# A change to a kernel

A Trainium2 kernel in raw Bass. Each change is traced through the code before it is run; then its result is given, and at the end why.

## The inputs

From the reference program:

~~~python
kernel_name = 'mk_seq_preln_d4_jaxref_r8_9a0b2e'
~~~

The reference program's inputs, by name, type and shape:

~~~text
L0_attn_x: float32 [4, 512, 128]
L0_attn_in_proj_w: float32 [2176, 128]
L0_attn_conv_w: float32 [1024, 1, 4]
L0_attn_conv_b: float32 [1024]
L0_attn_A_param: float32 [16, 64, 64]
L0_attn_ln_w: float32 [1024]
L0_attn_ln_b: float32 [1024]
L0_attn_out_proj_w: float32 [128, 1024]
L0_ffn_W_r: float32 [128, 128]
L0_ffn_W_k: float32 [128, 128]
L0_ffn_W_v: float32 [128, 128]
L0_ffn_mu_r: float32 [128]
L0_ffn_mu_k: float32 [128]
L1_attn_ln_g: float32 [128]
L1_attn_ln_b: float32 [128]
L1_attn_W_in: float32 [128, 512]
L1_attn_conv_w: float32 [256, 1, 4]
L1_attn_conv_b: float32 [256]
L1_attn_W_xproj: float32 [256, 40]
L1_attn_W_dt: float32 [8, 256]
L1_attn_b_dt: float32 [256]
L1_attn_A_log: float32 [256, 16]
L1_attn_D: float32 [256]
L1_attn_W_out: float32 [256, 128]
L1_ffn_Wr: float32 [8, 128]
L1_ffn_W1: float32 [8, 128, 512]
L1_ffn_b1: float32 [8, 512]
L1_ffn_W2: float32 [8, 512, 128]
L1_ffn_b2: float32 [8, 128]
L2_attn_qkv_w: float32 [384, 128]
L2_attn_proj_w: float32 [128, 128]
L2_attn_alpha_log: float32 [16]
L2_attn_beta_log: float32 [16]
L2_ffn_w1_w: float32 [512, 128]
L2_ffn_w1_s: float32 [512]
L2_ffn_w2_w: float32 [512, 128]
L2_ffn_w2_s: float32 [512]
L2_ffn_h1_w: float32 [512, 512]
L2_ffn_h1_s: float32 [512]
L2_ffn_h2_w: float32 [512, 512]
L2_ffn_h2_s: float32 [512]
L2_ffn_w3_w: float32 [128, 512]
L2_ffn_w3_s: float32 [128]
L3_attn_W_in: float32 [128, 512]
L3_attn_W_A: float32 [256, 16]
L3_attn_W_B: float32 [256, 16]
L3_attn_W_C: float32 [256, 16]
L3_attn_W_out: float32 [256, 128]
L3_attn_norm_w: float32 [256]
L3_ffn_Wg: float32 [128, 8]
L3_ffn_w_gate: float32 [8, 128, 512]
L3_ffn_b_gate: float32 [8, 512]
L3_ffn_w_up: float32 [8, 128, 512]
L3_ffn_b_up: float32 [8, 512]
L3_ffn_w_down: float32 [8, 512, 128]
L3_ffn_b_down: float32 [8, 128]
~~~

## The kernel

This version passes the check below. Parts that the changes do not touch are left out, as marked.

~~~python
from contextlib import ExitStack
import concourse.bass as bass
from concourse import mybir
F32 = mybir.dt.float32
F32R = mybir.dt.float32r
BF16 = mybir.dt.bfloat16
U32 = mybir.dt.uint32
I32 = mybir.dt.int32
ALU = mybir.AluOpType
ACT = mybir.ActivationFunctionType
AX = mybir.AxisListType
P = 128
T = 512
NC = T // P
NS = 2
NB = 4
ROUNDS = NB // NS
PAD = 3
NE = 8
PAIR = 2
NBLK = PAIR * 2 * T // P + NE - 1
NGRP = (NBLK + 3) // 4
# ... lines 23 to 39 left out
for _k, _w in WCOLS:
    WOFF[_k] = (_n, _w)
    _n += _w
WTOT = _n
# ... lines 44 to 50 stand in the diff
    POFF[_k] = (_n, _w)
    _n += _w
PTOT = _n
CCOLS = [("ident", P), ("tri", T), ("iota8", NE), ("blocks", NBLK + 1), ("limits", PAIR * NC), ("pick", 32),
         ("pos", T), ("m_ref", REF + 64), ("mod128", P), ("mod64", P)]
# ... lines 56 to 66 left out
NMT = 1280
RING = 4
SPARE = 2
EW = (1024 + 4 + P, 1536 + 8 + P)
# ... lines 71 to 76 stand in the diff
PLAYS = [[(k, r) for r in range(ROUNDS) for k in (*FRONT, 3, *BACK)] + [(7, 0)],
# ... lines 78 to 83 stand in the diff
    return (blocks_of(m, i) + 3) // 4
def visits(m, i, own=True):
    play = PLAYS[i % NS]
    upto = play.index((7 if m else 3, i // NS)) + own
    return [(int(k == 7), r * NS + i % NS) for k, r in play[:upto] if k in (3, 7)]
def stores(m, i, half, own=True):
    return sum((groups_of(*v) + 1 - half) // 2 for v in visits(m, i, own))
RUNS = {
# ... lines 92 to 112 left out
    "dve": [
# ... lines 114 to 119 left out
        1, 3, 1, 7, 2, 1, 2, 1, 1, 4, 1, 1, 1, 1, 1, 2, 4, 1, 2, 1, 1, 1, 1, 2, 10, 1, 1, 2, 2, 1, 1, 1, 2,
        1, 1, 1, 2, 2, 1, 3, 13, 1, 3, 1, 3, 1, 4, 1, 5, 1, 3, 1, 3, 1, 4, 1, 5, 1, 3, 1, 2, 1, 15, 1, 5, 1,
        5, 1, 5, 1, 3, 1, 1, 1, 1, 6, 2, 2, 1, 4, 1, 2, 2, 17, 3, 2, 1, 1, 4, 1, 2, 1, 2, 1, 2, 1, 39, 3, 3,
        2, 1, 19, 1, 1, 1, 2, 1, 4, 2, 4, 1, 2, 1, 6, 1, 2, 1, 1, 3, 3, 1, 1, 2, 2, 1, 2, 4, 3, 3, 2, 2, 1,
# ... lines 124 to 133 stand in the diff
    def __init__(self, sems, base, total, before):
        self.sems, self.base, self.total, self.before = sems, base, total, before
    def __getitem__(self, i):
        return self.sems[i % NS]
    def at(self, i, k):
        return self.before(i) + self.base + (self.total[i % NS] if k == -1 else k + 1)
# ... lines 140 to 145 stand in the diff
                        for label in sp_order(int(layer == 7), k) + ["out"] * (PAIR * (layer == 7))]
              for k in range(NS)]
    met = [0] * NS
    order = []
    for k in turns("sp"):
        if met[k] < len(labels[k]):
            label = labels[k][met[k]]
            if label and label[2][0] == "w":
                order.append((label[0], label[1], int(label[2][1:])))
        met[k] += 1
    return order
def ring_plan():
    order, held, used, plan = expert_loads(), [None] * (RING + SPARE), [0] * (RING + SPARE), {}
    place = {load: k for k, load in enumerate(order)}
    for load in order:
        slots = range(RING + SPARE * load[0])
        slot = min(slots, key=lambda k: -1 if held[k] is None else place[held[k]])
        used[slot] += 1
# ... lines 164 to 170 stand in the diff
    def sem(name):
        return ctx.enter_context(nc.semaphore(name))
    with ctx:
        W = sb("weights", [P, WTOT])
        PR = sb("params", [P, PTOT])
        CN = sb("consts", [P, COFF["pos"][0]])
# ... lines 177 to 179 left out
        ring = sb("expert_ring", [P, RING, EW[1]])
# ... lines 181 to 185 left out
        MT = [sb(f"mt{s}", [P, NMT]) for s in range(NS)] * ROUNDS
        KEY = [sb(f"key{s}", [P, NKEY]) for s in range(NS)] * ROUNDS
# ... lines 188 to 192 left out
        UP = [sb(f"up{s}", [P, 2, PAD + T]) for s in range(NS)] * ROUNDS
        CV = [sb(f"cv{s}", [P, 2, T]) for s in range(NS)] * ROUNDS
# ... lines 195 to 207 left out
        nhalf = sb("nhalf", [P, PAIR * NC])
        ones = sb("ones", [P, 1])
        sc = sb("setup_cols", [P, 17])
        stat = [sb(f"stat{s}", [P, PAIR * NC, 2, 6]) for s in range(NS)] * ROUNDS
        mv = [sb(f"mv{s}", [P, PAIR * NC, 2]) for s in range(NS)] * ROUNDS
        ve = [sb(f"ve{s}", [P, PAIR * NC]) for s in range(NS)] * ROUNDS
        rstd = [sb(f"rstd{s}", [P, PAIR * NC]) for s in range(NS)] * ROUNDS
# ... lines 215 to 221 left out
        YS = [MT[s][:, 0:2 * T].rearrange("p (g n) -> p g n", g=2) for s in range(NB)]
        SG = [KEY[s][:, 0:2 * T].rearrange("p (g n) -> p g n", g=2) for s in range(NB)]
        YG = [[UP[s][:, :, PAD:PAD + T], YS[s]] for s in range(NB)]
        def small(s, at, n, rows=P):
            return KEY[s][0:rows, 2 * T + at:2 * T + at + n]
        def early(s, at, n, rows=P):
            return KEY[s][0:rows, at:at + n]
        class Routing:
            def __init__(self, m, s):
                self.n = c2 = members(m, s) * NC
                self.blocks = nb = blocks_of(m, s)
                self.oneh = small(s, 0, 16 * c2).rearrange("p (r c e) -> p r c e", r=2, c=c2)
                self.top = small(s, 128, 8 * c2).rearrange("p (c n) -> p c n", c=c2)
                self.shifted = small(s, 192, 8 * c2).rearrange("p (c n) -> p c n", c=c2)
                self.mass = small(s, 256, 2 * c2).rearrange("p (k c) -> p k c", k=2)
                self.posu = small(s, 272, 2 * c2).bitcast(U32)
                self.place = early(s, 0, 16 * c2).rearrange("p (r c e) -> p r c e", r=2, c=c2)
                self.cnt = early(s, 128, 8 * c2).rearrange("p (e c) -> p e c", e=NE)
                self.posf = early(s, 224, 2 * c2)
# ... lines 241 to 251 stand in the diff
        wsem = [sem(f"in_w{i}") for i in range(4)]
        setup_dve = sem("setup_dve")
        setup_act = sem("setup_act")
        setup_pe = sem("setup_pe")
        known = sem("known")
        go = {e: sem(f"go_{e}") for e in ("pe", "act", "dve", "pool")}
        general_ended = sem("general_ended")
        stored = sem("stored")
        x_in = [sem(f"x_in{i}") for i in range(NB)]
        ring_in = [sem(f"ring_in{i}") for i in range(RING + SPARE)]
        expert_out = [sem(f"expert_out_stream{s}") for s in range(NS)]
        scattered = [sem(f"scattered{s}") for s in range(NS)] * ROUNDS
        gathered = [[[sem(f"gathered{s}_{h}_{r}") for r in range(2)] for h in range(PAIR)] for s in range(NS)] * ROUNDS
        xg_in = [[sem(f"xg_in{s}_{g}") for g in range(NGRP)] for s in range(NS)] * ROUNDS
# ... lines 266 to 271 stand in the diff
        stage_sems = {(e, n, s): sem(f"{e}_stage{n}_stream{s}")
                      for e, m in (("pe", 9), ("act", 7), ("dve", 9), ("pool", 4)) for n in range(m) for s in range(NS)}
        raised = {}
        now = [-1]
        nth = {}
# ... lines 277 to 280 left out
        def S(engine, *total):
# ... lines 282 to 286 left out
            def before(i):
# ... lines 288 to 290 left out
                return sum(raised.get((engine, n, l), (0,) * NS)[i % NS] for l, _ in play[:play.index((layer, i // NS))])
            return Signal([stage_sems[engine, n, s] for s in range(NS)], 0, total, before)
# ... lines 293 to 354 left out
        class Moe:
            def __init__(self, gated):
                layer_begins()
                m = int(gated)
                each = [members(m, s) for s in range(NS)]
# ... lines 360 to 374 left out
                self.pos = S("dve", 1)
                self.h = S("dve", *[n * m for n in blocks])
                self.y = Signal(expert_out, 0, blocks, lambda i: sum(blocks_of(*v) for v in visits(m, i, False)))
# ... lines 378 to 429 left out
        def pr(name, j=0, n=1):
            o, _ = POFF[name]
            return PR[:, o + j:o + j + n]
        def cn(name, rows=P):
            o, width = COFF[name]
            kept, staged = COFF["pos"][0], COFF["m_ref"][0]
            return CN[0:rows, o:o + width] if o < kept else SETUP[0:rows, o - staged:o - staged + width]
# ... lines 437 to 443 left out
            return PS[:, 4 * (s % NS) + k, :]
        def bank4(s, k):
            return PS[:, 4 * (s % NS) + k, :].rearrange("p (c n) -> p c n", c=NC)
        def expert_bank(m, s, r, b):
# ... lines 448 to 453 stand in the diff
        STREAMS = range(NS)
        def whole(programs, s):
            for layer, r in PLAYS[s]:
                if layer in programs:
# ... lines 458 to 465 left out
        def first_block_general(eng, name, program, own=None):
            eng.wait_ge(zeroed, 64)
            in_general[0] = True
            for r in range(ROUNDS):
                if own:
                    own[0] = 0
                for s in STREAMS:
                    for _ in program(r * NS + s):
                        pass
                if name != "pool":
# ... lines 476 to 478 left out
                    continue
# ... lines 480 to 490 left out
        def _(sp):
            sp.dma_start(BIG1[1][:, 0, :], a_d).then_inc(in_sem["a"], 16)
            sp.dma_start(PR[:], p_d).then_inc(in_sem["p"], 16)
            kept, staged = COFF["pos"][0], COFF["m_ref"][0]
            sp.dma_start(CN[:], c_d[:, 0:kept]).then_inc(in_sem["c"], 16)
            for i in STREAMS:
                sp.dma_start(X[i][:], x_d[i]).then_inc(x_in[i], 16)
            sp.dma_start(SETUP[0:N0, 0:CTOT - staged], c_d[0:N0, staged:CTOT]).then_inc(in_sem["tables"], 16)
            sp.dma_start(W[:, cuts[0]:cuts[1]], w_d[:, cuts[0]:cuts[1]]).then_inc(wsem[0], 16)
            sp.wait_ge(wsem[0], 16)
            sp.dma_start(rden[:], c_d[:, kept:staged]).then_inc(in_sem["pos"], 16)
            sp.dma_start(R8[:], r8_d).then_inc(in_sem["r8"], 16)
            sp.dma_start(STAGE, sel_d[:, 0:2 * NB0 * P]).then_inc(in_sem["selr"], 16)
            sp.wait_ge(setup_pool, 1)
            for k in STREAMS:
                flat = xs_d[k].rearrange("(p b) n -> p (b n)", p=P)
# ... lines 507 to 512 stand in the diff
                def layer(s):
                    g = moe[m]
                    xs = xs_d[s % NS].rearrange("(b p) n -> p b n", p=P)
                    ys = ys_d[s % NS].rearrange("(b p) n -> p b n", p=P)
                    for label in sp_order(m, s):
                        n = int(label[1:])
                        yield
                        if label[0] == "w":
                            slot, _, previous = plan[m, s, n]
                            if n == 0:
                                sp.wait_ge(g.eb[s], g.eb.at(s, 0))
                            e = sp.value_load(whoi[s][0:1, n:n + 1], min_val=0, max_val=NE - 1)
                            if previous:
                                pm, pi, pb = previous
                                sp.wait_ge(moe[pm].y[pi], moe[pm].y.at(pi, pb))
                            elif slot >= RING:
                                for i in range(NB - NS, NB):
                                    sp.wait_ge(x_done[1][i], x_done[1].at(i, 0))
# ... lines 531 to 536 stand in the diff
                                sp.wait_ge(scattered[s], 2 * NC * 16 * sum(members(*v) for v in visits(m, s)))
                            elif n >= 4:
                                sp.wait_ge(g.tr[s], g.tr.at(s, n - 4))
                            sp.dma_start(XG[s][:, n % 4, 0:blocks * P].rearrange("p (b n) -> p b n", b=blocks),
                                         xs[:, 4 * n:4 * n + blocks]).then_inc(xg_in[s][n], 16)
                        else:
                            sp.wait_ge(g.y[s], g.y.at(s, 4 * n + blocks - 1))
                            sp.dma_start(ys[:, 4 * n:4 * n + blocks],
                                         YS[s][:, n % 2, 0:blocks * P].rearrange("p (b n) -> p b n", b=blocks))\
# ... lines 546 to 551 stand in the diff
            walk("sp", {3: moe_loads(0), 7: moe_loads(1)})
            sp.wait_ge(stored, 16 * NB)
        @block.gpsimd
        def _(pool):
# ... lines 556 to 598 left out
            def experts(m):
                def layer(s):
                    g = moe[m]
                    yield from ln(g.n, s, members(m, s))
                    posu = routing[m][s].posu
                    xh = (XH[s], XH2[s])
                    for h in range(members(m, s)):
                        for r in range(2):
                            for c in range(NC):
                                j = r * routing[m][s].n + h * NC + c
                                yield
                                if h == r == c == 0:
                                    pool.wait_ge(g.pos[s], g.pos.at(s, 0))
# ... lines 612 to 617 stand in the diff
                                j = r * routing[m][s].n + h * NC + c
                                yield
                                if h == r == c == 0:
                                    for half in range(2):
                                        pool.wait_ge(ys_out[s][half], 16 * stores(m, s, half))
                                pool.indirect_dma_start(YG[s][h][:, r, c * P:(c + 1) * P], None,
                                                        ys_d[s % NS][0:blocks_of(m, s) * P],
                                                        bass.IndirectOffsetOnAxis(ap=posu[:, j:j + 1], axis=0))\
                                    .then_inc(gathered[s][h][r], 16)
# ... lines 627 to 638 left out
        def _(act):
            own = [0]
            def step(ins):
                own[0] += 1
                ins.then_inc(act_own, 1)
                act.wait_ge(act_own, own[0])
            def setup():
                act.wait_ge(in_sem["p"], 16)
                act.activation(sc[0:N0, 0:1], pr("a0")[0:N0], ACT.Exp).then_inc(setup_act, 1)
                act.activation(nega[:, :], pr("alog", 0, 32), ACT.Exp).then_inc(setup_act, 1)
                act.activation(sc[:, 2:3], pr("alpha"), ACT.Exp).then_inc(setup_act, 1)
                act.activation(sc[:, 3:4], pr("beta"), ACT.Exp).then_inc(setup_act, 1)
# ... lines 651 to 658 left out
            def later_weights():
                act.wait_ge(wsem[0], 16)
                for i in (1, 2, 3):
                    act.dma_start(W[:, cuts[i]:cuts[i + 1]], w_d[:, cuts[i]:cuts[i + 1]]).then_inc(wsem[i], 16)
                act.dma_start(SEL[:], sel_d[:, 2 * NB0 * P:]).then_inc(in_sem["sel"], 16)
            def turned(n, s, gain=None, k=0, read=None):
# ... lines 665 to 668 left out
                if gain:
                    act.activation(XT[s][:, PAD:PAD + T], bank(s, 3), ACT.Identity, bias=pr("b1g"),
                                   scale=pr("g1")).then_inc(n.xT[s], 1)
                else:
                    act.activation(XT[s][:, PAD:PAD + T], bank(s, 3), ACT.Copy).then_inc(n.xT[s], 1)
            def state_space(general):
                def conv_block(s, b):
# ... lines 676 to 681 left out
                    if b >= 1:
# ... lines 683 to 687 left out
                        elif j == 0:
# ... lines 689 to 695 left out
                def inputs_general(s):
# ... lines 697 to 699 left out
                    act.dma_start(decay, a_d).then_inc(g_dma, 16)
# ... lines 701 to 712 left out
                def layer(s):
# ... lines 714 to 729 left out
                    for j in range(8):
# ... lines 731 to 734 left out
                        act.activation(BIG2[s][:, j % 4, :], bank(s, j % 2), ACT.Identity, bias=pr("lnb", j),
                                       scale=pr("lnw", j)).then_inc(l0_yn[s], 1)
# ... lines 737 to 745 left out
            def mamba(s):
# ... lines 747 to 762 left out
                for j in range(2):
                    yield
                    act.wait_ge(m_dt[s], m_dt.at(s, j))
                    act.activation(CV[s][:, j, :], bank(s, 2 + j), ACT.Abs, bias=pr("b_dt", j))
                    last = act.activation(UP[s][:, j, PAD:PAD + T], bank(s, 2 + j), ACT.Relu, bias=pr("b_dt", j))
# ... lines 768 to 785 left out
            def route(g, s):
                yield
                act.wait_ge(g.sh[s], g.sh.at(s, 0))
                chances = routing[moe.index(g)][s].shifted
# ... lines 790 to 800 left out
            def experts(m):
                def layer(s):
                    g = moe[m]
                    yield from turned(g.n, s)
                    if members(m, s) == PAIR:
# ... lines 806 to 809 left out
                    for b in range(blocks_of(m, s)):
# ... lines 811 to 818 left out
                        elif b >= 4:
# ... lines 820 to 844 left out
            def ternary(s):
                yield from turned(n5, s)
                for j in range(4):
# ... lines 848 to 851 left out
                    act.activation(CV[s][:, j % 2, :], bank(s, j % 2), ACT.Silu, scale=pr("w1_s", j))\
                        .then_inc(t_sa[s], 1)
                for p, g, src, dst in ((t_p1, t_g1, "h1_s", 4), (t_p2, t_g2, "h2_s", 0)):
                    for j in range(4):
# ... lines 856 to 859 left out
                        act.activation(BIG1[s][:, dst + j, :], bank(s, j), ACT.Gelu, scale=pr(src, j)).then_inc(g[s], 1)
            def last_scan(s):
# ... lines 862 to 895 left out
                for j in range(2):
                    yield
                    act.wait_ge(s_y[s], s_y.at(s, j))
                    act.activation(BIG1[s][:, 2 + j, :], bank(s, j), ACT.Identity, scale=pr("normw", j))
                    act.activation(BIG1[s][:, 4 + j, :], bank(s, j), ACT.Square).then_inc(s_yt[s], 1)
            setup()
            act.wait_ge(known, 3)
            alike = act.value_load(flag[0:1, 0:1], min_val=0, max_val=1)
            with act.If(alike == 0):
                first_block_general(act, "act", state_space(True), own)
# ... lines 906 to 911 stand in the diff
            def step(ins):
                own[0] += 1
                ins.then_inc(dve_own, 1)
                dve.wait_ge(dve_own, own[0])
            def setup():
# ... lines 917 to 940 left out
                dve.tensor_scalar(factored[:, :], bank(0, 2)[:, 0:1], float(N0), None, ALU.is_equal)
# ... lines 942 to 951 left out
            def late_setup():
                yield
                dve.tensor_scalar(omu[:, 0:2], pr("mu_r", 0, 2), -1.0, 1.0, ALU.mult, ALU.add)
                dve.tensor_scalar(nega[:, :], nega[:, :], -1.0, None, ALU.mult)
                dve.wait_ge(setup_act, 5)
                step(dve.tensor_scalar(sc[:, 6:8], sc[:, 4:6], EPS6, None, ALU.add))
                step(dve.tensor_tensor(sc[:, 8:9], sc[:, 6:7], sc[:, 7:8], ALU.mult))
                step(dve.tensor_scalar(sc[:, 9:10], sc[:, 8:9], 8.0 ** 0.5, None, ALU.mult))
                dve.wait_ge(in_sem["pos"], 16)
# ... lines 961 to 970 left out
            def variance(s, parts, done, eps, chunks=NC):
# ... lines 972 to 974 left out
                dve.tensor_scalar(ve[s][:, 0:chunks], mv[s][:, 0:chunks, 1], eps, None, ALU.add).then_inc(done[s], 1)
            def norm(n, s, *pairs):
                for h, (src, dst) in enumerate(pairs):
# ... lines 978 to 980 left out
                variance(s, 1, n.var, LN_EPS, len(pairs) * NC)
                yield
                dve.wait_ge(n.rs[s], n.rs.at(s, 0))
                for h, (src, dst) in enumerate(pairs):
# ... lines 985 to 989 left out
            def after_previous(layer, s):
                at = PLAYS[s % NS].index((layer, s // NS))
                if at and not in_general[0]:
                    before, r = PLAYS[s % NS][at - 1]
                    dve.wait_ge(x_done[before][s], x_done[before].at(r * NS + s % NS, -1))
# ... lines 995 to 1000 left out
            def pair_norm(layer, s):
# ... lines 1002 to 1004 left out
                yield from norm(norms[layer], s, *both[0:members(layer // 4, s)])
            def conv(s, j, wcol, bcol):
                u, v = UP[s], CV[s]
                step(dve.tensor_scalar(v[:, j, :], u[:, j, PAD:PAD + T], pr(*wcol(3)), pr(*bcol), ALU.mult, ALU.add))
                step(dve.scalar_tensor_tensor(v[:, j, :], u[:, j, 2:2 + T], pr(*wcol(2)), v[:, j, :], ALU.mult, ALU.add))
                step(dve.scalar_tensor_tensor(v[:, j, :], u[:, j, 1:1 + T], pr(*wcol(1)), v[:, j, :], ALU.mult, ALU.add))
                return dve.scalar_tensor_tensor(v[:, j, :], u[:, j, 0:T], pr(*wcol(0)), v[:, j, :], ALU.mult, ALU.add)
# ... lines 1012 to 1018 left out
            def add_x(s, src, done=None):
                ins = dve.tensor_tensor(X[s][:, :, :], X[s][:, :, :], src, ALU.add)
# ... lines 1021 to 1024 left out
            def state_space(general):
# ... lines 1026 to 1038 left out
                def scan_general(s):
                    decay, rows, y, h = KEY[1], KEY[0], CV[s][:, 1, :], BIG2[s]
                    dve.sem_inc(l0_mt[s], 4)
                    dve.wait_ge(l0_xc[s], l0_xc.at(s, 7))
                    for j in range(NB0):
                        dve.wait_ge(l0_up[s], l0_up.at(s, j))
                        for t in (3, 2, 1, 0):
                            if t == 3:
                                dve.tensor_scalar(CV[s][:, 0, :], UP[s][:, 0, PAD:PAD + T], pr("conv0_w", 4 * j + 3),
                                                  pr("conv0_b", j), ALU.mult, ALU.add)
                            else:
                                dve.scalar_tensor_tensor(CV[s][:, 0, :], UP[s][:, 0, t:t + T], pr("conv0_w", 4 * j + t),
                                                         CV[s][:, 0, :], ALU.mult, ALU.add)
# ... lines 1052 to 1055 left out
                        with dve.Fori(0, N0) as n:
                            dve.tensor_scalar(rows[0:N0, 0:T], BT[s][:, :], ident[0:N0, bass.ds(n, 1)], None, ALU.mult)
                            dve.tensor_scalar(rows[0:N0, T:2 * T], Q128[s][:, :], ident[0:N0, bass.ds(n, 1)], None, ALU.mult)
# ... lines 1059 to 1062 left out
                            dve.tensor_tensor_scan(h[:, 1, :], decay[:, bass.ds(n + j * N0, 1)].broadcast_to([P, T]),
                                                   h[:, 0, :], 0.0, ALU.mult, ALU.add)
# ... lines 1065 to 1067 left out
                            dve.tensor_tensor(y, y, h[:, 2, :], ALU.add)
# ... lines 1069 to 1078 left out
                def layer(s):
# ... lines 1080 to 1110 left out
                    for h in range(2):
                        yield
                        dve.wait_ge(l0_o[s], l0_o.at(s, h))
                        if general:
                            last = dve.tensor_tensor(X[s][:, :, :], X[s][:, :, :], bank4(s, 2 + h), ALU.add)
                        else:
                            last = dve.scalar_tensor_tensor(X[s][:, :, :], bank4(s, 2 + h), factored[:, 0:1], X[s][:, :, :],
                                                            ALU.mult, ALU.add)
# ... lines 1119 to 1123 left out
            def feed_forward(s):
# ... lines 1125 to 1130 left out
                dve.scalar_tensor_tensor(b[:, 1, :], now, pr("mu_k"), b[:, 3, :], ALU.mult, ALU.add).then_inc(f0_mix[s], 1)
                dve.scalar_tensor_tensor(b[:, 0, :], now, pr("mu_r"), b[:, 2, :], ALU.mult, ALU.add).then_inc(f0_mix[s], 1)
# ... lines 1133 to 1138 left out
                step(dve.scalar_tensor_tensor(b[:, 7, :], b[:, 6, :], 1.0, bank(s, 2), ALU.add, ALU.mult))
                dve.scalar_tensor_tensor(X[s][:, :, :], b[:, 7, :].rearrange("p (c n) -> p c n", c=NC), 0.5, X[s][:, :, :],
                                         ALU.mult, ALU.add).then_inc(x_done[1][s], 1)
            def mamba(s):
# ... lines 1143 to 1150 left out
                dve.tensor_scalar(ve[s][:, NC:2 * NC], mv[s][:, 0:NC, 1], 1.0 + LN_EPS, LN_EPS * LN_EPS, ALU.mult,
                                  ALU.add).then_inc(n2.var[s], 1)
                dve.tensor_scalar(ve[s][:, 0:NC], mv[s][:, 0:NC, 1], LN_EPS, None, ALU.add).then_inc(n2o.var[s], 1)
# ... lines 1154 to 1174 left out
                for j in range(2):
                    yield
                    dve.wait_ge(m_sp[s], m_sp.at(s, j))
                    step(dve.tensor_tensor(BIG1[s][:, j, :], CV[s][:, j, :], UP[s][:, j, PAD:PAD + T], ALU.add))
                    dve.tensor_tensor(BIG1[s][:, 2 + j, :], BIG1[s][:, j, :], BIG1[s][:, 4 + j, :], ALU.mult)\
                        .then_inc(m_mix[s], 1)
                for n in range(NM):
# ... lines 1182 to 1186 left out
                    for j in range(2):
# ... lines 1188 to 1191 left out
                        dve.tensor_tensor_scan(UP[s][:, j, PAD:PAD + T], CV[s][:, j, :], BIG2[s][:, j, :], 0.0,
                                               ALU.mult, ALU.add).then_inc(m_scan[s], 1)
# ... lines 1194 to 1202 left out
                for j in range(2):
                    step(dve.scalar_tensor_tensor(BIG2[s][:, j, :], BIG1[s][:, 4 + j, :], pr("dm", j), bank(s, j),
                                                  ALU.mult, ALU.add))
# ... lines 1206 to 1212 left out
            def route(m, s):
                g, v = moe[m], routing[m][s]
                c2, nb = v.n, v.blocks
                for h in range(members(m, s)):
# ... lines 1217 to 1226 left out
                step(dve.tensor_tensor(v.oneh,
                                       cn("iota8").unsqueeze(1).unsqueeze(1).broadcast_to([P, 2, c2, NE]),
                                       v.topf[:, :, 0:2].rearrange("p c r -> p r c").unsqueeze(3)
                                       .broadcast_to([P, 2, c2, NE]), ALU.is_equal))
                dve.tensor_tensor(v.chosen, v.oneh[:, 0], v.oneh[:, 1], ALU.add).then_inc(g.mk[s], 1)
                dve.tensor_tensor(v.shifted, v.top, v.top[:, :, 0:1].broadcast_to([P, c2, NE]), ALU.subtract)\
# ... lines 1233 to 1235 left out
                ranks = bank(s, 0)[:, 0:c2 * NE].rearrange("p (c e) -> p c e", c=c2)
                counts = bank(s, 0)[:, c2 * NE:(c2 + 1) * NE]
                used, ends, first = spans[s][:, 0, :], spans[s][:, 1, :], spans[s][:, 2, :]
                step(dve.tensor_tensor(v.cnt, counts.unsqueeze(2).broadcast_to([P, NE, c2]),
                                       cn("limits")[:, 0:c2].unsqueeze(1).broadcast_to([P, NE, c2]), ALU.is_gt))
                step(dve.tensor_reduce(used, v.cnt, AX.X, ALU.add))
                step(dve.tensor_tensor_scan(ends, ones[:, 0:1].broadcast_to([P, NE]), used, 0.0, ALU.mult, ALU.add))
# ... lines 1243 to 1245 left out
                dve.tensor_reduce(whof[s][:, 0:nb], v.past, AX.X, ALU.add)
                step(dve.tensor_scalar(first, first, float(P), -1.0, ALU.mult, ALU.add))
                dve.tensor_scalar(whoi[s][:, 0:nb], whof[s][:, 0:nb], NE - 1.0, None, ALU.min).then_inc(g.eb[s], 1)
                step(dve.tensor_tensor(v.place[:, 0], ranks, first.unsqueeze(1).broadcast_to([P, c2, NE]), ALU.add))
                dve.tensor_tensor(v.place[:, 1], v.place[:, 0], v.oneh[:, 1], ALU.mult)
# ... lines 1251 to 1256 stand in the diff
                step(dve.reciprocal(v.mass[:, 1, :], v.mass[:, 0, :]))
                step(dve.tensor_tensor(v.top[:, :, 0:2], v.shifted[:, :, 0:2],
                                       v.mass[:, 1, :].unsqueeze(2).broadcast_to([P, c2, 2]), ALU.mult))
            def result(m, s, b):
                g = moe[m]
# ... lines 1262 to 1268 stand in the diff
                    .then_inc(g.y[s], 1)
            def gated_sum(m, s):
                for h in range(members(m, s)):
# ... lines 1272 to 1278 stand in the diff
                        if r == 0:
                            step(last)
                        else:
                            last.then_inc(x_done[7 if m else 3][s], 1)
# ... lines 1283 to 1288 left out
            def experts_silu(s):
# ... lines 1290 to 1292 left out
                for b in range(NBLK):
# ... lines 1294 to 1299 left out
                    for k in range(4):
                        cols = slice(k * P, (k + 1) * P)
                        last = dve.scalar_tensor_tensor(HID[s][:, b % 4, cols], expert_bank(1, s, 1, b)[:, cols],
                                                        bias[:, k:k + 1],
                                                        SG[s][:, b % 2, cols], ALU.add, ALU.mult)
# ... lines 1305 to 1307 left out
                yield from result(1, s, NBLK - 1)
                yield from gated_sum(1, s)
            def attention(s):
                yield from layer_norm(4, s)
                for k in range(3):
# ... lines 1313 to 1316 left out
                    else:
                        dve.tensor_scalar(BIG1[s][:, k, :], bank(s, k), 0.0, EPS6, ALU.max, ALU.add).then_inc(a_f[s], 1)
# ... lines 1319 to 1323 left out
                for b in range(NB0):
# ... lines 1325 to 1330 left out
                    dve.tensor_tensor_scan(UP[s][:, 0, PAD:PAD + T], ones[:, 0:1].broadcast_to([P, T]), CV[s][:, 1, :],
                                           0.0, ALU.mult, ALU.add).then_inc(a_cum[s], 1)
# ... lines 1333 to 1345 left out
                if s == 0:
                    dve.wait_ge(wsem[3], 16)
                    dve.tensor_scalar(w("s_abc"), w("s_abc"), 0.5, None, ALU.mult)
                    dve.tensor_scalar(pr("normw", 0, 2), pr("normw", 0, 2), 0.5, None, ALU.mult)
            def ternary(s):
                yield from layer_norm(5, s)
                for j in range(4):
# ... lines 1353 to 1355 left out
                    dve.scalar_tensor_tensor(BIG1[s][:, j, :], bank(s, 2 + j % 2), pr("w2_s", j), CV[s][:, j % 2, :],
# ... lines 1357 to 1359 left out
                step(dve.tensor_tensor(XH[s], bank4(s, 0), pr("w3_s", 0, P).unsqueeze(1).broadcast_to([P, NC, P]), ALU.mult))
                add_x(s, XH[s], x_done[5])
            def last_scan(s):
                yield from layer_norm(6, s)
                for j in range(2):
                    yield
                    dve.wait_ge(s_slg[s], s_slg.at(s, 2 + j))
                    dve.scalar_tensor_tensor(BIG1[s][:, j, :], UP[s][:, j, PAD:PAD + T], 1.0, CV[s][:, j, :],
                                             ALU.add, ALU.mult).then_inc(s_xi[s], 1)
# ... lines 1369 to 1374 left out
                step(dve.tensor_tensor_scan(Q128[s][0:N3, :], ones[0:N3, 0:1].broadcast_to([N3, T]), cum, 0.0,
                                            ALU.mult, ALU.add))
# ... lines 1377 to 1393 left out
                dve.tensor_scalar(ve[s][:, 0:NC], bank(s, 3)[:, 0:NC], 1.0 / 1024, RMS_EPS, ALU.mult, ALU.add)\
# ... lines 1395 to 1398 left out
                for c in range(NC):
                    last = dve.scalar_tensor_tensor(X[s][:, c, :], bank4(s, 2)[:, c, :], rstd[s][:, c:c + 1],
                                                    X[s][:, c, :], ALU.mult, ALU.add)
# ... lines 1402 to 1409 left out
        def _(pe):
# ... lines 1411 to 1435 left out
            def state_space(general):
                win = lambda j: w("l0_in", j * P, P)
                def conv_block(s, b):
                    yield
                    if b < 8:
                        if b < 2:
                            pe.wait_ge(l0_mt[s], l0_mt.at(s, b))
                        elif b == 5 or b == 6:
# ... lines 1444 to 1448 left out
                    if b >= 1:
# ... lines 1450 to 1454 left out
                        elif j == 4 or j == 5:
# ... lines 1456 to 1505 left out
                def layer(s):
# ... lines 1507 to 1510 left out
                    for k in range(8):
# ... lines 1512 to 1516 left out
                        elif k >= 4:
# ... lines 1518 to 1554 left out
            def mamba(s):
# ... lines 1556 to 1566 left out
                pe.wait_ge(in_sem["r8"], 16)
# ... lines 1568 to 1577 left out
                for n in range(NM):
# ... lines 1579 to 1582 left out
                    for k in range(2):
# ... lines 1584 to 1587 left out
                        elif n:
# ... lines 1589 to 1604 left out
            def route(m, s):
                g, c2, chosen = moe[m], routing[m][s].n, routing[m][s].chosen
                yield
                pe.wait_ge(g.mk[s], g.mk.at(s, 0))
                end = c2 * NE
                pe.matmul(bank(s, 0)[:, 0:end], trib[:, :], chosen, start=True, stop=False)
                for c in range(c2 - 1):
                    left = c2 - 1 - c
                    pe.matmul(bank(s, 0)[:, end - left * NE:end], oneb[:, 0:1].broadcast_to([P, P]),
                              chosen[:, c, :].unsqueeze(1).broadcast_to([P, left, NE]), start=False,
                              stop=(c == c2 - 2))
                for c in range(c2):
                    last = pe.matmul(bank(s, 0)[:, end:end + NE], oneb[:, 0:1].broadcast_to([P, P]), chosen[:, c, :],
                                     start=(c == 0), stop=(c == c2 - 1))
                last.then_inc(g.rk[s], 1)
            def turn_slots(g, s, k):
                m = moe.index(g)
                yield
                pe.wait_ge(xg_in[s][k], 16 * sum(groups_of(*v) > k for v in visits(m, s)))
                if k == 0:
                    pe.wait_ge(g.pos[s], g.pos.at(s, 0))
                elif k in (2, 3):
                    pe.wait_ge(g.gt[s], g.gt.at(s, k - 2))
                elif k >= 4:
# ... lines 1629 to 1632 left out
            def down(m, s, b):
# ... lines 1634 to 1640 left out
                group = {0: 2, 1: 3, 4: 4, 9: 5}.get(b, NGRP)
                if group < groups_of(m, s):
                    pe.wait_ge(g.gt[s], g.gt.at(s, group))
# ... lines 1644 to 1647 left out
            def experts(m, name):
                def layer(s):
                    g = moe[m]
                    for h in range(members(m, s)):
# ... lines 1652 to 1656 left out
                    for b in range(blocks_of(m, s)):
# ... lines 1658 to 1660 left out
                        slot, use, _ = plan[m, s, b]
                        for r in range(m + 1):
# ... lines 1663 to 1668 left out
                            if m and s % NS == 1 and b == 1:
                                pe.wait_ge(g.h[s - 1], g.h.at(s - 1, NBLK - 1))
                            elif m and b > s % NS:
# ... lines 1672 to 1681 left out
            def attention(s):
                yield from turn(n4, s)
                pe.wait_ge(wsem[2], 16)
                pe.wait_ge(in_sem["sel"], 16)
# ... lines 1686 to 1791 left out
def layout(i):
    import numpy as np
    f = {k: np.asarray(v) for k, v in i.items()}
    blocks = lambda a: np.concatenate([a[k * P:(k + 1) * P] for k in range(a.shape[0] // P)], 1)
    cols = lambda v: np.ascontiguousarray(v.reshape(-1, P).T)
# ... lines 1797 to 1799 left out
    gap = np.zeros((2 * P, 16), np.float32)
    hk = {
# ... lines 1802 to 1805 left out
        "m_x": blocks(np.concatenate([bc, bc, bc, wx[:, 0:8]], 1)), "m_out": blocks(f["L1_attn_W_out"]),
# ... lines 1807 to 1809 left out
        "s_abc": blocks(np.concatenate([x for k in "ABC" for x in (f["L3_attn_W_" + k], gap)], 1)),
        "s_out": blocks(f["L3_attn_W_out"]), "r3": f["L3_ffn_Wg"],
    }
    wts = np.concatenate([hk[k] for k, _ in WCOLS], 1)
    tap = lambda a: a[:, 0, :].reshape(-1, P, 4).transpose(1, 0, 2).reshape(P, -1)
    a0 = f["L0_attn_A_param"][0, 0]
    pk = {
# ... lines 1817 to 1819 left out
        "conv1_b": cols(f["L1_attn_conv_b"]), "b_dt": cols(f["L1_attn_b_dt"]),
        "alog": f["L1_attn_A_log"].reshape(2, P, NM).transpose(1, 0, 2).reshape(P, 32), "dm": cols(f["L1_attn_D"]),
        "w1_s": cols(f["L2_ffn_w1_s"]), "w2_s": cols(f["L2_ffn_w2_s"]),
        "h1_s": cols(f["L2_ffn_h1_s"]), "h2_s": cols(f["L2_ffn_h2_s"]), "normw": cols(f["L3_attn_norm_w"]),
# ... lines 1824 to 1829 stand in the diff
    t = np.arange(T)
    ck = {
        "ident": np.eye(P, dtype=np.float32),
        "tri": (np.arange(P)[:, None] <= t[None, :]).astype(np.float32),
        "pos": row(t + 1), "m_ref": row(np.arange(REF + 64) - REF), "mod128": row(t[:P]), "mod64": row(t[:P] % 64),
        "iota8": row(np.arange(NE)), "blocks": row(np.arange(NBLK + 1)), "limits": row(np.arange(PAIR * NC) * P),
        "pick": (np.arange(P)[:, None] % 32 == np.arange(32)[None, :]).astype(np.float32),
    }
    cst = np.concatenate([ck[k] for k, _ in CCOLS], 1)
    r = np.arange(P)
    h2, d, e = r // 64, r // 8 % 8, r % 8
    one = lambda rows: (r[:, None] == rows[None, :]).astype(np.float32)
    byd = [one(8 * (2 * b + h2) + d) for b in range(NB0)]
    bye = [one(8 * (2 * b + h2) + e) for b in range(NB0)]
    sel = np.concatenate(byd + bye + [m.T for m in bye], 1)
    w1, w2 = f["L1_ffn_W1"], f["L1_ffn_W2"]
    fold = lambda a: a.reshape(NE, 4, P, P).transpose(0, 2, 1, 3).reshape(NE, P, 4 * P)
    percol = lambda a: a.reshape(NE, 4, P).transpose(0, 2, 1)
    perrow = lambda a: np.broadcast_to(a[:, None, :], (NE, P, P))
    x4 = lambda a: a.reshape(4, NC, P, P)
    return {
        "x": x4(f["L0_attn_x"]).transpose(0, 2, 1, 3), "w": wts, "p": prm, "c": cst, "sel": sel,
        "a": f["L0_attn_A_param"].reshape(NB0, P, N0).transpose(1, 0, 2).reshape(P, NB0 * N0),
# ... lines 1853 to 1859 stand in the diff
         for k, a in arrays.items()}
# ... lines 1861 to 1868 stand in the diff
    from concourse.bass_utils import run_bass_kernel_spmd as _run
    arrays = {k: _np.ascontiguousarray(v) for k, v in layout(inputs).items()}
    nc = _bacc.Bacc("TRN2", target_bir_lowering=False, num_devices=1, dynamic_dma_scratch_size=8192)
    build(nc, arrays)
    r = _run(nc, [{f"in_{k}_dram": v for k, v in arrays.items()}], core_ids=[0])
    return r.results[0]["out_0_dram"]
~~~

## The check

Each version is built for the chip and then run in the instruction-level simulator with its race detector on. The run must end, and the outputs must be finite and agree with the reference within bounds. A version can fail by a data race, a semaphore race, a deadlock, NaN or inf, wrong values, a read of memory that it has not written, or a refusal by the build. The simulator fills memory that was never written with NaN and refuses most reads of bytes that still belong to an earlier tile.

## Change 1, to the kernel above

~~~diff
--- before.py
+++ after.py
@@ -44,7 +44,7 @@
 PCOLS = [("conv0_w", 32), ("conv0_b", 8), ("lnw", 8), ("lnb", 8), ("mu_r", 1), ("mu_k", 1),
          ("g1", 1), ("b1g", 1), ("conv1_w", 8), ("conv1_b", 2), ("b_dt", 2), ("alog", 32), ("dm", 2),
          ("w1_s", 4), ("w2_s", 4), ("h1_s", 4), ("h2_s", 4), ("normw", 2),
-         ("alpha", 1), ("beta", 1), ("a0", 1), ("w3_s", P)]
+         ("alpha", 1), ("beta", 1), ("a0", 1), ("w3_s", P), ("pairs", 2 * PAIR * NC)]
 POFF = {}
 _n = 0
 for _k, _w in PCOLS:
@@ -71,6 +71,8 @@
 SP_MOE = ["w0", "w1", "x0", "x1", "x2", "x3", "w2", "w3", "x4", "w4", "w5", "w6", "x5", "w7", "y0", "w8", "w9", "w10",
           "w11", "y1", "w12", "w13", "w14", "w15", "y2", "w16", "w17", "w18", "w19", "y3", "w20", "w21", "w22", "y4", "y5"]
 GROUPS_AT = {1: (2, 3), 5: (4,), 10: (5,)}
+SP_LAST = ["w0", "w1", "x0", "x1", "x2", "x3", "w2", "w3", "x4", "w4", "w5", "x5", "i0", "w6", "w7", "w8", "w9", "w10",
+           "w11", "w12", "w13", "w14", "w15", "w16", "w17", "w18", "w19", "w20", "w21", "w22"]
 SP_ALONE = ["w0", "w1", "x0", "x1", "x2", "x3", "w2", "w3", "w4", "w5", "w6", "w7", "y0", "w8", "w9", "w10", "w11", "y1",
             "w12", "w13", "w14", "y2", "y3"]
 FRONT, BACK = (0, 1, 2), (4, 5, 6)
@@ -78,6 +80,8 @@
          [(k, r) for r in range(ROUNDS) for k in FRONT] + [(3, 0)] + [(k, r) for r in range(ROUNDS) for k in BACK] + [(7, 0)]]
 def members(m, i):
     return 1 if (m, i % NS) == (0, 0) else PAIR
+def placed_by_rows(m, i):
+    return (m, i % NS) == (1, 1)
 def blocks_of(m, i):
     return members(m, i) * 2 * T // P + NE - 1
 def groups_of(m, i):
@@ -124,10 +128,10 @@
         2, 1, 4, 1, 2, 4, 6, 3, 2, 1, 4, 1, 2, 1, 4, 1, 2, 1, 13, 5, 1, 3, 1, 2, 1, 3, 1, 37],
     "pool": [
         1, 1, 1, 1, 1, 1, 1, 1, 1, 1, 2, 2, 4, 1, 2, 1, 2, 1, 2, 1, 2, 1, 2, 1, 2, 2, 1, 2, 8, 8, 9, 3, 1,
-        9, 1, 4, 1, 1, 1, 1, 1, 17, 1, 2, 14, 3, 1, 3, 1, 4, 1, 4, 1, 2, 1, 1, 9, 1, 10, 3, 1, 1, 18, 19,
-        16, 16],
+        9, 1, 4, 1, 1, 1, 1, 1, 17, 1, 2, 14, 3, 1, 3, 1, 4, 1, 4, 1, 2, 1, 1, 9, 1, 10, 3, 1, 1, 18, 35,
+        16, 23],
     "sp": [
-        1, 1, 23, 35, 57, 7, 1, 6, 1, 4, 1, 20],
+        1, 1, 23, 35, 57, 7, 1, 6, 1, 4, 1, 15],
 }
 NLAYERS = 8
 class Signal:
@@ -140,6 +144,8 @@
 def turns(who):
     return [i % 2 for i, run in enumerate(RUNS[who]) for _ in range(run)]
 def sp_order(m, i):
+    if placed_by_rows(m, i):
+        return SP_LAST
     return SP_MOE if members(m, i) == PAIR else SP_ALONE
 def expert_loads():
     labels = [[None] + [(int(layer == 7), r * NS + k, label) for layer, r in PLAYS[k] if layer in (3, 7)
@@ -164,7 +170,8 @@
         plan[load] = slot, used[slot], held[slot]
         held[slot] = load
     return plan
-def network(nc, x_d, w_d, p_d, c_d, sel_d, a_d, e1_d, e3_d, r8_d, xs_d, ys_d, out_d, layers=NLAYERS):
+def network(nc, x_d, w_d, p_d, c_d, sel_d, a_d, e1_d, e3_d, r8_d, l_d, xs_d, ys_d, list_d, rows_d, out_d,
+            layers=NLAYERS):
     ctx = ExitStack()
     def sb(name, shape, dt=F32):
         return ctx.enter_context(nc.sbuf_tensor(name, shape, dt))
@@ -241,11 +248,17 @@
                 self.chosen = early(s, 240, 4 * c2).bitcast(BF16).rearrange("p (c e) -> p c e", c=c2)
                 self.topi = early(s, 296, 8 * c2).bitcast(U32).rearrange("p (c n) -> p c n", c=c2)
                 self.topf = early(s, 360, 8 * c2).rearrange("p (c n) -> p c n", c=c2)
+                self.turnu = small(s, 320, 2 * c2).bitcast(U32)
+                self.turnf = small(s, 408, 2 * c2)
+                self.fore = small(s, 336, 2 * c2)
+                self.spotf = small(s, 352, 2 * c2)
+                self.spotu = small(s, 368, 2 * c2).bitcast(U32)
                 self.past = early(s, 424, nb * NE, 1).rearrange("p (b e) -> p b e", b=nb)
         routing = [[Routing(m, s) for s in range(NS)] * ROUNDS for m in range(2)]
         whoi = [small(s, 288, 24, 1).bitcast(I32) for s in range(NB)]
         spans = [early(s, 192, 32).rearrange("p (k e) -> p k e", k=4) for s in range(NB)]
         whof = [early(s, 272, 24, 1) for s in range(NB)]
+        row_of = small(1, 384, NBLK).bitcast(U32)
         trib = sb("tri_bf16", [P, P], BF16)
         oneb = sb("one_bf16", [P, 1], BF16)
         in_sem = {n: sem(f"in_{n}") for n in ("p", "c", "pos", "tables", "selr", "sel", "r8", "a")}
@@ -266,6 +279,11 @@
         ys_out = [[sem(f"ys_out{s}_{g}") for g in range(2)] for s in range(NS)] * ROUNDS
         setup_pool = sem("setup_pool")
         zeroed = sem("scratch_zeroed")
+        list_filled = sem("list_filled")
+        spot = sem("spot")
+        listed = sem("listed")
+        list_in = sem("list_in")
+        placed = [sem(f"placed{g}") for g in range(2)]
         dve_own = sem("dve_own")
         act_own = sem("act_own")
         g_dma, g_row, g_ps, g_sum = (sem(f"g_{n}") for n in ("dma", "row", "ps", "sum"))
@@ -448,6 +466,13 @@
             if m and s % NS == 1 and b % 2:
                 return bank(s - 1, r)
             return bank(s, r if m else b % 2)
+        def blocks_placed(half):
+            return sum(1 for b in range(NBLK) if b // 4 % 2 == half)
+        def rows_of(h, r):
+            at = P + (r * PAIR + h) * T
+            return rows_d[at:at + T].rearrange("(c p) n -> p c n", p=P)
+        def back_to(s, h, r):
+            return YG[s][h][:, r, 0:T].rearrange("p (c n) -> p c n", c=NC)
         def chunk(s, c):
             return XT[s][:, PAD + c * P:PAD + (c + 1) * P]
         ident = cn("ident")
@@ -507,6 +532,7 @@
                 for lo, hi in ((0, 4 * T), (4 * T, NBLK * P)):
                     sp.dma_start(flat[:, lo:hi], BIG2[1][:, :, :].rearrange("p k n -> p (k n)")[:, 0:hi - lo])\
                         .then_inc(zeroed, 16)
+            sp.dma_start(list_d.rearrange("(p b) o -> p (b o)", p=P), l_d).then_inc(list_filled, 16)
             for i in range(NS, NB):
                 sp.dma_start(X[i][:], x_d[i]).then_inc(x_in[i], 16)
             def moe_loads(m):
@@ -531,6 +557,10 @@
                             src = (e3_d if m else e1_d)[bass.ds(e, 1)].rearrange("o p n -> p (o n)")
                             sp.dma_start(expert_slot(m, s, n)[:, 0:EW[m]], src).then_inc(ring_in[slot], 16)
                             continue
+                        if label[0] == "i":
+                            sp.wait_ge(listed, 16 * 2 * PAIR * NC)
+                            sp.dma_start(row_of, list_d.rearrange("(p b) o -> p (b o)", p=P)).then_inc(list_in, 16)
+                            continue
                         blocks = min(4, blocks_of(m, s) - 4 * n)
                         if label[0] == "x":
                             if n == 0:
@@ -546,6 +576,11 @@
                                 .then_inc(ys_out[s][n % 2], 16)
                     for r in range(PAIR * m):
                         yield
+                        if r == 0 and placed_by_rows(m, s):
+                            for half in range(2):
+                                sp.wait_ge(placed[half], 16 * blocks_placed(half))
+                            for h in range(PAIR):
+                                sp.dma_start(back_to(s, h, 0), rows_of(h, 0)).then_inc(gathered[s][h][0], 16)
                         sp.wait_ge(x_done[layers - 1][s], x_done[layers - 1].at(s, r))
                         sp.dma_start(out_d[r * NS + s], X[r * NS + s][:]).then_inc(stored, 16)
                 return layer
@@ -612,6 +647,23 @@
                                     pool.wait_ge(zeroed, 64)
                                 pool.indirect_dma_start(xs_d[s % NS], bass.IndirectOffsetOnAxis(ap=posu[:, j:j + 1], axis=0),
                                                         xh[h][:, c, :], None).then_inc(scattered[s], 16)
+                    if placed_by_rows(m, s):
+                        for j in range(2 * PAIR * NC):
+                            yield
+                            if j == 0:
+                                pool.wait_ge(list_filled, 16)
+                                pool.wait_ge(spot, 1)
+                            pool.indirect_dma_start(list_d, bass.IndirectOffsetOnAxis(ap=routing[m][s].spotu[:, j:j + 1], axis=0),
+                                                    pr("pairs", j).bitcast(U32), None).then_inc(listed, 16)
+                        for b in range(NBLK):
+                            yield
+                            if b == 0:
+                                pool.wait_ge(list_in, 16)
+                            pool.wait_ge(g.y[s], g.y.at(s, b))
+                            pool.indirect_dma_start(rows_d, bass.IndirectOffsetOnAxis(ap=row_of[:, b:b + 1], axis=0),
+                                                    YS[s][:, b // 4 % 2, b % 4 * P:(b % 4 + 1) * P], None)\
+                                .then_inc(placed[b // 4 % 2], 16)
+                        return
                     for h in range(members(m, s)):
                         for r in range(2):
                             for c in range(NC):
@@ -906,6 +958,10 @@
             decay_tables()
             walk("act", dict(enumerate([state_space(False), feed_forward, mamba, experts(0), attention, ternary,
                                         last_scan, experts(1)])))
+            for half in range(2):
+                act.wait_ge(placed[half], 16 * blocks_placed(half))
+            for h in range(PAIR):
+                act.dma_start(back_to(1, h, 1), rows_of(h, 1)).then_inc(gathered[1][h][1], 16)
         @block.vector
         def _(dve):
             own = [0]
@@ -1251,6 +1307,13 @@
                 step(dve.tensor_tensor(v.place[:, 0], v.place[:, 0], v.oneh[:, 0], ALU.mult))
                 step(dve.tensor_reduce(v.posf, v.place.rearrange("p r c e -> p (r c) e"), AX.X, ALU.add))
                 dve.tensor_copy(v.posu, v.posf).then_inc(g.pos[s], 1)
+                if placed_by_rows(m, s):
+                    dve.wait_ge(g.pos[s], g.pos.at(s, 0))
+                    step(dve.tensor_scalar(v.turnu, v.posu, 7, None, ALU.logical_shift_right))
+                    dve.tensor_copy(v.turnf, v.turnu)
+                    step(dve.tensor_scalar(v.fore, v.posf, float(NBLK), None, ALU.mult))
+                    step(dve.scalar_tensor_tensor(v.spotf, v.turnf, 1.0 - P * NBLK, v.fore, ALU.mult, ALU.add))
+                    dve.tensor_copy(v.spotu, v.spotf).then_inc(spot, 1)
                 yield
                 dve.wait_ge(g.ex[s], g.ex.at(s, 0))
                 step(dve.tensor_reduce(v.mass[:, 0, :], v.shifted[:, :, 0:2] if m else v.shifted, AX.X, ALU.add))
@@ -1262,7 +1325,9 @@
                 yield
                 dve.wait_ge(g.dn[s], g.dn.at(s, b))
                 group, cols = b // 4, slice(b % 4 * P, (b % 4 + 1) * P)
-                if b % 4 == 0 and group >= 2:
+                if b % 4 == 0 and group >= 2 and placed_by_rows(m, s):
+                    dve.wait_ge(placed[group % 2], 16 * 4 * (group // 2))
+                elif b % 4 == 0 and group >= 2:
                     dve.wait_ge(ys_out[s][group % 2], 16 * (stores(m, s, group % 2, False) + group // 2))
                 dve.tensor_tensor(YS[s][:, group % 2, cols], bank4(s, 2 + b % 2)[:, 0, :],
                                   expert_slot(m, s, b)[:, EW[m] - P:EW[m]], ALU.add)\
@@ -1272,7 +1337,8 @@
                     x = X[h * NS + s]
                     for r in range(2):
                         yield
-                        dve.wait_ge(gathered[s][h][r], 64 * sum(members(*v) > h for v in visits(m, s)))
+                        before = 64 * sum(members(*v) > h for v in visits(m, s, False))
+                        dve.wait_ge(gathered[s][h][r], before + (16 if placed_by_rows(m, s) else 64))
                         for c in range(NC):
                             last = dve.scalar_tensor_tensor(x[:, c, :], YG[s][h][:, r, c * P:(c + 1) * P],
                                                             routing[m][s].top[:, h * NC + c, r:r + 1], x[:, c, :], ALU.mult, ALU.add)
@@ -1824,6 +1890,8 @@
         "alpha": np.repeat(f["L2_attn_alpha_log"], 8)[:, None], "beta": np.repeat(f["L2_attn_beta_log"], 8)[:, None],
         "a0": np.concatenate([a0, a0])[:, None],
         "w3_s": np.broadcast_to(f["L2_ffn_w3_s"], (P, P)),
+        "pairs": np.ascontiguousarray(P + np.arange(2 * PAIR * NC)[None, :] * P + np.arange(P)[:, None], np.int32)
+                 .view(np.float32),
     }
     prm = np.concatenate([pk[k] for k, _ in PCOLS], 1)
     row = lambda v: np.broadcast_to(np.asarray(v, np.float32), (P, len(v)))
@@ -1853,7 +1921,7 @@
         "e1": np.concatenate([w1, fold(w2), percol(f["L1_ffn_b1"]), perrow(f["L1_ffn_b2"])], 2),
         "e3": np.concatenate([f["L3_ffn_w_gate"], f["L3_ffn_w_up"], fold(f["L3_ffn_w_down"]),
                               percol(f["L3_ffn_b_gate"]), percol(f["L3_ffn_b_up"]), perrow(f["L3_ffn_b_down"])], 2),
-        "r8": f["L1_attn_W_dt"],
+        "r8": f["L1_attn_W_dt"], "l": np.repeat(np.arange(P, dtype=np.uint32)[:, None], NBLK, 1),
     }
 def build(nc, arrays, layers=NLAYERS):
     d = {k: nc.dram_tensor(f"in_{k}_dram", a.shape, mybir.dt.from_np(a.dtype), kind="ExternalInput").ap()
@@ -1861,8 +1929,10 @@
     out = nc.dram_tensor("out_0_dram", (4, T, P), F32, kind="ExternalOutput").ap()
     xs, ys = ([nc.dram_tensor(f"{n}{s}_dram", (NBLK * P, P), F32, kind="Internal").ap() for s in range(NS)]
               for n in ("slots", "results"))
-    network(nc, d["x"], d["w"], d["p"], d["c"], d["sel"], d["a"], d["e1"], d["e3"], d["r8"], xs, ys,
-            out.rearrange("b (c p) n -> b p c n", c=NC), layers)
+    lists = nc.dram_tensor("lists_dram", (P * NBLK, 1), U32, kind="Internal").ap()
+    rows = nc.dram_tensor("rows_dram", (P + 2 * PAIR * T, P), F32, kind="Internal").ap()
+    network(nc, d["x"], d["w"], d["p"], d["c"], d["sel"], d["a"], d["e1"], d["e3"], d["r8"], d["l"], xs, ys,
+            lists, rows, out.rearrange("b (c p) n -> b p c n", c=NC), layers)
 def kernel(**inputs):
     import numpy as _np
     import concourse.bacc as _bacc
~~~

### Trace

1. Hunks in diff order.
 - PCOLS gains "pairs", 16 columns of PR (64 bytes per partition).
 - SP_LAST is a new label list with "i0" and no "y"; `placed_by_rows` is true for m=1, stream 1; `sp_order` returns SP_LAST there.
 - RUNS: pool 19→35 and last 16→23; sp last 20→15.
 - `network` takes l_d, list_d, rows_d. Routing gains turnu, turnf, fore, spotf, spotu; `row_of` lies in KEY[1].
 - Semaphores list_filled, spot, listed, list_in, placed[2].
 - Helpers blocks_placed, rows_of, back_to.
 - SP: list fill, "i0" load, two row loads. Pool: 16 list scatters and 23 row scatters replace 16 gathers. ACT: two row loads after its walk.
 - DVE: five instructions in route, a new wait in `result`, a new count in `gated_sum`.
 - Host: "pairs", "l", and DRAM tensors lists and rows.

2. Small columns. NBLK = 2·2·512/128+7 = 23 and c2 = 8. Offsets past 2T: oneh 0–128, top 128–192, shifted 192–256, mass 256–272, posu 272–288, whoi 288–312, turnu 320–336, fore 336–352, spotf 352–368, spotu 368–384, row_of 384–407, turnf 408–424. Nothing overlaps. The highest column is 1024+424 = 1448; NKEY is in omitted lines, so that bound cannot be checked. PR grows by only 64 bytes, so no space sum is formed. Six semaphores are added; the printed declarations come to well under 256.

3. Does the index arithmetic hold? For slot q = 128·b+p, `logical_shift_right` by 7 gives b. `fore` = 23q, and `spotf` = b·(1−2944)+23q = 23p+b. With q=130: b=1, 2990−2943 = 47 = 23·2+1. This matches `"(p b) o -> p (b o)"`. The largest value is 2943 and the largest intermediate about 67,700, below 2^24, so fp32 is exact. For the integer shift, the Trainium skill's page on scalar operands says bit-vector mode passes raw bits, which suits U32 input and output.

4. Are the DVE dependences met? posu is written by the copy that increments g.pos, and `dve.wait_ge(g.pos[s], ...)` follows. turnu is stepped. turnf is not stepped, but the next instruction, fore, is, and DVE is strict FIFO by the skill's PSUM page. fore reads only posf. spotf then reads both after the step, and spotu reads a stepped spotf. These reads close.

5. Is posf still intact? posf is `early` 224–240, inside KEY[1][:, 0:1024], which SG covers, and fore reads it after g.pos has been raised. ACT writes SG for block 0 only after x0 is loaded (`scattered`), turned by PE, and multiplied. None of those printed waits names spot. DVE is in order, so any later DVE increment on that path, such as an h of stream 0 that ACT needs first, orders fore before ACT's write. ACT's block loop is in omitted lines. The question remains open, with the printed lines showing no definite missing edge.

6. List scatter. list_d is filled by SP from l_d: entry (p,b) = p. Pool waits `list_filled` 16 and `spot` 1. Each of 16 scatters writes `pr("pairs", j)`; all 2048 slots are distinct, so no entry is named twice. `pr` data arrived before DVE's earlier uses, and spot passes that order on. "i0" waits `listed` at 16·16 = 256, the full total. Pool waits `list_in` 16 before row_of. Every read is of written bytes.

7. Row values. pairs[p,j] = 128+128j+p with j = 8r+4h+c. `rows_of(h, r)` begins at 128+(2r+h)·512, plus 128c+p: equal. The rows tensor has 128+2048 rows, so the last index, 2175, fits. All 2048 rows read back are written. Rows 0–127 are never read.

8. Unlisted slots. Row scatters of different blocks can name the same row p below 128, with no wait between them. The DMA page says two DMAs through one engine are not ordered, so which dump value remains is unordered. Is it a fault? Within one DMA, row numbers are unique, since dump rows equal the partition. No output reads these rows, so values are unaffected. A detector resolving dynamic indices to addresses and counting dead writes could object; the printed code does not show how indirect destinations are recorded. This is a residual risk.

9. YS reuse. Pool scatters b after `g.y` reaches b, raising placed[b//4%2]. DVE at b=8 waits placed[0] ≥ 64: blocks 0–3 make exactly 64, and block 8's increment needs g.y(8), after the wait. At b=12 placed[1] ≥ 64; at b=16 placed[0] ≥ 128; at b=20 placed[1] ≥ 128. Finals are 12 blocks (192) and 11 blocks (176). No partial increments can stand in for missing ones.

10. Read-back. SP and ACT each wait both final counts, so every row is landed and every YS read is complete before `back_to` overwrites UP or YS (h=1). SP uses r=0, ACT r=1: disjoint halves. `before` for stream 1 is one earlier visit (0,1) with two members: 64 per (h, r); the new target is 80 and each load adds 16. Stream 0 still gets earlier visits plus 64. Agreed.

11. Turn counts. SP_LAST has 30 labels against 35, so 20→15 agrees. Pool adds 16 list turns (19→35) and replaces 16 gathers with 23 rows (16→23). Both counts close.

12. Is there a deadlock? SP's stream 1 runs give: w0,w1,x0–x3,w2; then stream 0's y5; w3,x4,w4,w5,x5,i0; stream 0's out; w6–w9; out; w10–w22 and two out turns, the first with both read-backs. i0 needs list scatters, which need route and `list_filled`, neither behind i0. Pool's row scatters follow stream 0's 16 gathers, which need y5, already issued before i0. DVE's tail 13,5,1,3,1,2,1,3,1,37 puts 13 stream 1 turns before stream 0's last sum, while the first `placed` wait is at b=8, reached inside the 37. Blocks through b=5 have weights before out0, and 8 stream 1 turns precede that x_done. w6–w9 follow out0. No cycle appears. ACT's final waits come after its walk, with none of its own work owed.

13. Weighing. Indices, counts, turns and read-back agree. The open risks are the late posf read under SG and dump-row writes, both short of a shown failure. The riskiest access is `back_to` for h=1 over YS, closed by both `placed` waits. The forecast is a pass.

Verdict before the run: it passes the check (chance of passing: 70 in 100).

### Result

The version failed with a data race.

~~~text
RaceCondition: Single-core race (core 0)
WRITE(rows_dram) without proper synchronization with prior op WRITE(rows_dram) that updates placed0 to 48, but this WRITE only waited on placed0 >= 0. Both are SDMA packets (numbered per (queue, engine) ring, over the whole run, in the order their producers registered them): prior is packet #130 on SWDGE queue 0 (qPoolDynamic) engine 8; current is packet #132 on SWDGE queue 0 (qPoolDynamic) engine 8: same ring (engine 8), but no packet from #130 up to (not including) #132 carries DMB or WB, and a bit on the later packet itself orders nothing before it. Remedy: DMB or WB on the earlier packet ( [cut]
Prior Instruction I-2543 :  PL DMACopy out=[dt.float32@rows_dram_set:[[128, 2176], [1, 128]]] in=[dt.float32@mt1_set+256:[[1280, 128], [1, 128]], dt.uint32@key1_set+1410:[[1792, 128], [1, 1]], R[Pool_last_index_2541]] queue=qPoolDynamic mode=Copy oob_is_err=True cce_op=AluOpType.bypass single_packet=False ant_dge_precooked=False  update:S[placed0]+=16
Current Instruction I-2551 :  PL DMACopy out=[dt.float32@rows_dram_set:[[128, 2176], [1, 128]]] in=[dt.float32@mt1_set+512:[[1280, 128], [1, 128]], dt.uint32@key1_set+1412:[[1792, 128], [1, 1]], R[Pool_last_index_2549]] queue=qPoolDynamic mode=Copy oob_is_err=True cce_op=AluOpType.bypass single_packet=False ant_dge_precooked=False  update:S[placed1]+=16
~~~

## Trying a fix

Step 8 found it. Prior I-2543 scatters block 2 (`mt1_set+256`, `placed0` to 48); current I-2551 scatters block 4 (`mt1_set+512`, `placed1`). Packets #130 and #132 both write an unlisted partition's row below 128, unordered. The `l` fill must give every slot its own spare row.

~~~diff
--- before.py
+++ after.py
@@ -470,5 +470,5 @@
             return sum(1 for b in range(NBLK) if b // 4 % 2 == half)
         def rows_of(h, r):
-            at = P + (r * PAIR + h) * T
+            at = NBLK * P + (r * PAIR + h) * T
             return rows_d[at:at + T].rearrange("(c p) n -> p c n", p=P)
         def back_to(s, h, r):
@@ -1891,5 +1891,5 @@
         "a0": np.concatenate([a0, a0])[:, None],
         "w3_s": np.broadcast_to(f["L2_ffn_w3_s"], (P, P)),
-        "pairs": np.ascontiguousarray(P + np.arange(2 * PAIR * NC)[None, :] * P + np.arange(P)[:, None], np.int32)
+        "pairs": np.ascontiguousarray((NBLK + np.arange(2 * PAIR * NC)[None, :]) * P + np.arange(P)[:, None], np.int32)
                  .view(np.float32),
     }
@@ -1922,5 +1922,5 @@
         "e3": np.concatenate([f["L3_ffn_w_gate"], f["L3_ffn_w_up"], fold(f["L3_ffn_w_down"]),
                               percol(f["L3_ffn_b_gate"]), percol(f["L3_ffn_b_up"]), perrow(f["L3_ffn_b_down"])], 2),
-        "r8": f["L1_attn_W_dt"], "l": np.repeat(np.arange(P, dtype=np.uint32)[:, None], NBLK, 1),
+        "r8": f["L1_attn_W_dt"], "l": np.arange(P * NBLK, dtype=np.uint32).reshape(P, NBLK),
     }
 def build(nc, arrays, layers=NLAYERS):
@@ -1931,5 +1931,5 @@
               for n in ("slots", "results"))
     lists = nc.dram_tensor("lists_dram", (P * NBLK, 1), U32, kind="Internal").ap()
-    rows = nc.dram_tensor("rows_dram", (P + 2 * PAIR * T, P), F32, kind="Internal").ap()
+    rows = nc.dram_tensor("rows_dram", (NBLK * P + 2 * PAIR * T, P), F32, kind="Internal").ap()
     network(nc, d["x"], d["w"], d["p"], d["c"], d["sel"], d["a"], d["e1"], d["e3"], d["r8"], d["l"], xs, ys,
             lists, rows, out.rearrange("b (c p) n -> b p c n", c=NC), layers)
~~~

Slot (p, b) now defaults to row 23p+b, below 2944, and pair rows run from 2944 to 4991 in a tensor of 4992 rows. No two row scatters name one row, and `rows_of` shifts by the same base. Turn counts, semaphores and on-chip space stay unchanged. Blocks 0 to 4 ran before the message, which speaks against the `posf` risk; the late `placed` waits and the read-backs remain unexercised. Chance of passing: 87 in 100.

The patched version stopped with an error in the simulator.

~~~text
RuntimeError: Attempt to update semaphore #140 gathered1_0_0 but it's being used by a software dma
~~~

### A second try, on top of the first

The first fault is gone: the `rows_dram` race no longer appears, and another fault that it hid now shows. `gathered1_0_0` is `gathered[1][0][0]`. In layer 3, stream 1, Pool's `indirect_dma_start` raises it four times by 16, a software DMA. In layer 7 change 1 lets SP's `back_to(s, h, 0)` load raise the same semaphore, after both `placed` waits, and SP's queue is a hardware one. The simulator refuses that owner. ACT's load does the same to `gathered[1][h][1]`. The repair has to give each of the four loads a semaphore of its own and make `gated_sum` wait on it for 16. Moving the loads to Pool would keep the old semaphores but undo the split over SP and ACT. `listed` and `placed` are raised by Pool alone, `list_filled` and `list_in` by SP alone.

~~~diff
--- before.py
+++ after.py
@@ -285,4 +285,5 @@
         list_in = sem("list_in")
         placed = [sem(f"placed{g}") for g in range(2)]
+        rows_in = [[sem(f"rows_in{h}_{r}") for r in range(2)] for h in range(PAIR)]
         dve_own = sem("dve_own")
         act_own = sem("act_own")
@@ -581,5 +582,5 @@
                                 sp.wait_ge(placed[half], 16 * blocks_placed(half))
                             for h in range(PAIR):
-                                sp.dma_start(back_to(s, h, 0), rows_of(h, 0)).then_inc(gathered[s][h][0], 16)
+                                sp.dma_start(back_to(s, h, 0), rows_of(h, 0)).then_inc(rows_in[h][0], 16)
                         sp.wait_ge(x_done[layers - 1][s], x_done[layers - 1].at(s, r))
                         sp.dma_start(out_d[r * NS + s], X[r * NS + s][:]).then_inc(stored, 16)
@@ -962,5 +963,5 @@
                 act.wait_ge(placed[half], 16 * blocks_placed(half))
             for h in range(PAIR):
-                act.dma_start(back_to(1, h, 1), rows_of(h, 1)).then_inc(gathered[1][h][1], 16)
+                act.dma_start(back_to(1, h, 1), rows_of(h, 1)).then_inc(rows_in[h][1], 16)
         @block.vector
         def _(dve):
@@ -1338,6 +1339,8 @@
                     for r in range(2):
                         yield
-                        before = 64 * sum(members(*v) > h for v in visits(m, s, False))
-                        dve.wait_ge(gathered[s][h][r], before + (16 if placed_by_rows(m, s) else 64))
+                        if placed_by_rows(m, s):
+                            dve.wait_ge(rows_in[h][r], 16)
+                        else:
+                            dve.wait_ge(gathered[s][h][r], 64 * sum(members(*v) > h for v in visits(m, s)))
                         for c in range(NC):
                             last = dve.scalar_tensor_tensor(x[:, c, :], YG[s][h][:, r, c * P:(c + 1) * P],
~~~

Each of the four new semaphores gets one increment of 16 from one hardware queue, and `gated_sum` waits for exactly that; Pool's gathers keep `gathered` to themselves. Turn counts do not change. Four more semaphores should fit: number 140 is the 41st printed declaration, so numbering likely starts at 100, and the printed ones would end near 236 of 256. Left-out declarations and a late race on the read-backs are the remaining risks. Chance of passing: 86 in 100.

The patched version passed the check.

The run bears out both causes: distinct spare rows removed the write race, and separate semaphores removed the mixed raising of `gathered`. The patch cures both faults and adds no order. It keeps the change's design and costs four semaphores and a `rows_dram` of 4992 rows instead of 2176. The semaphore numbering from 100 was a guess, and the patched version was not run on a chip.

## Why change 1 failed

Two DMA writes to the same bytes need the earlier one known complete, as by a completion wait, before the later one is issued; the first message shows that a shared ring does not supply it. The Trainium skill's DMA page says the same of two DMAs through one engine.

The collision holds on any input. There are 23·128 = 2944 slots, of which 2048 get a row from "pairs", so 896 dump writes share 128 rows. At least one row is then written from 7 or more blocks. The blocks form 6 groups, so two of those lie in one group, within which nothing waits on `placed`. Before the change SP stored whole groups to disjoint parts of `ys`, and no result was scattered. Only the checker objects to this fault: `rows_of` starts at row 128 in the failing version, so the shared rows are not read and no output value depends on them.

The second fault has its own rule, which the simulator enforces: a semaphore that a software DMA from Pool uses may not also be updated by a hardware DMA from SP. The same page advises dedicating a semaphore to DMA use. Before the change, Pool's gathers were the printed instructions that raised `gathered`, in both expert layers.

The trace in hindsight. Step 8 went wrong. It found the exact conflict, "Row scatters of different blocks can name the same row p below 128, with no wait between them", then set it aside because no output reads those rows. Being harmless to the values does not order two writes. The step also left "can" uncounted, though the counts make a collision certain. Its doubt whether dynamic indices are resolved gave no comfort, since a check by whole tensor would see these writes overlap as well. The pass with distinct rows, in the same tensor and with no added wait, shows that the checker does resolve them.

Step 10 also erred. It summed `gathered` to 80 and wrote "Agreed", but checked the total alone. The earlier 64 come from Pool's software DMAs and the last 16 from SP's or ACT's hardware DMA, and the simulator refuses that mixture. Step 13 then rated the open risks "both short of a shown failure".

Step 2 left NKEY open; the first message's 1792-column `key1` settles it, as column 1448 fits. Step 5's question about `posf` was raised by no run, and the patched version passed with those lines unchanged.

To carry over. When a change scatters padding to dump rows through several DMAs in flight, count the padding writes against the dump rows and require distinct rows or a completion wait, even if nothing reads them. When it moves a DMA to another queue, check who else raises its semaphore, not the total alone.
